# A change to a kernel

A Trainium2 kernel in raw Bass. Each change is traced through the code before it is run; then its result is given, and at the end why.

## The inputs

From the reference program:

~~~python
kernel_name = 'mk_vit_tower_cls_d1_tok_img768_r4_59e121'
~~~

The reference program's inputs, by name, type and shape:

~~~text
x: float32 [4, 3, 512, 192]
cls_tok: float32 [1, 1, 192]
L0_tok_freq_bands: float32 [6]
L0_tok_W: float32 [192, 6912]
L0_attn_norm1_w: float32 [192]
L0_attn_norm2_w: float32 [192]
L0_attn_wq: float32 [192, 512]
L0_attn_wk: float32 [192, 512]
L0_attn_wv: float32 [192, 192]
L0_attn_wo: float32 [192, 192]
L0_attn_bo: float32 [192]
L0_attn_u_param: float32 [8, 64]
L0_attn_v_param: float32 [8, 64]
L0_attn_w_pos: float32 [8, 64, 32]
L0_attn_w1: float32 [192, 384]
L0_attn_b1: float32 [384]
L0_attn_w2: float32 [384, 192]
L0_attn_b2: float32 [192]
L0_ffn_W1_w: float32 [192, 576]
L0_ffn_W1_b: float32 [576]
L0_ffn_W2_w: float32 [192, 192]
L0_ffn_W2_b: float32 [192]
L0_ffn_r_w: float32 [192, 8]
L0_ffn_r_b: float32 [8]
L0_ffn_fc_w: float32 [8, 192, 768]
L0_ffn_fc_b: float32 [8, 768]
L0_ffn_proj_w: float32 [8, 768, 192]
L0_ffn_proj_b: float32 [8, 192]
L0_ffn_ln1_w: float32 [192]
L0_ffn_ln1_b: float32 [192]
L0_ffn_ln2_w: float32 [192]
L0_ffn_ln2_b: float32 [192]
~~~

## The kernel

This version passes the check below. Parts that the changes do not touch are left out, as marked.

~~~python
from contextlib import ExitStack
import math
import numpy as np
import concourse.bass as bass
from concourse import mybir
ALU = mybir.AluOpType
ACT = mybir.ActivationFunctionType
AX = mybir.AxisListType
F32 = mybir.dt.float32
F32R = mybir.dt.float32r
BF16 = mybir.dt.bfloat16
U32 = mybir.dt.uint32
I32 = mybir.dt.int32
B = 4
N = 512
L = N + 1
D = 192
DC = D // 2
BANDS = 6
# ... lines 20 to 25 stand in the diff
TILES = [(t * TILE, min(TILE, L - t * TILE)) for t in range(5)]
NT = len(TILES)
WROWS = 112
H1, DK1, DV1, NPOS = 8, 64, 24, 32
REACH = 256
CHUNK, CHUNKS = 171, 3
POSW = (CHUNK - 1) * (CHUNKS - 1) + CHUNK
H2, DH2 = 12, 16
G4 = 4
VW = 32
FF1 = 2 * D
EXPERTS, TOPK, HID = 8, 2, 4 * D
HC = HID // 128
NO_SIGN = 0x7FFFFFFF
TWO_PI = 6.283185307179586
EPS = 1e-5
BIG = 1e30
GROUPS = [(c0, 2, f) for c0 in (0, 2) for f in range(BANDS)] + [(4, 1, j) for j in range(BANDS // 2)]
UNITS = [(c0 + i, f) for c0, n, f in GROUPS for i in range(n)]
NE = len(GROUPS)
NU = len(UNITS)
BLOCKS = ((0, 128), (128, 64))
# ... lines 48 to 51 left out
def embed_phase(nc, s):
    NF = 3
    sem = s.sem
# ... lines 55 to 57 left out
    consts_set, edges_set = sem("consts_set"), sem("edges_set")
    rounded, turn_done, aturn_done = sem("rounded"), sem("turn_done"), sem("aturn_done")
    sin_done, cos_done, feat_free, passed = sem("sin_done"), sem("cos_done"), sem("feat_free"), sem("turns_passed")
    w_hi, w_lo, hi_done, lo_done = sem("w_hi"), sem("w_lo"), sem("hi_done"), sem("feat_lo")
    pairs = [g for g in range(NE) if GROUPS[g][1] == 2]
    NPAIR = len(pairs)
    sums_done, tokens_done, stated, aggregated = sem("sums_done"), sem("tokens_done"), sem("stated"), sem("aggregated")
    rooted, inverted, y_ready, h1_ready = sem("rooted"), sem("inverted"), sem("y_ready"), sem("h1_ready")
    h1_flipped, h1_out, kept = sem("h1_flipped"), sem("h1_out"), sem("kept")
    cls_stated, cls_rooted, cls_rows, cls_flipped, cls_cols_set, cls_set = (
# ... lines 68 to 80 stand in the diff
        near = sb("near", [128, NF, 2, N], I32)
# ... lines 82 to 85 left out
        stats, mean_var = sb("stats", [128, 4, 6]), sb("mean_var", [128, 4, 2])
# ... lines 87 to 101 stand in the diff
        block = ctx.enter_context(nc.Block(no_gpsimd_drain=True))
# ... lines 103 to 108 stand in the diff
                    if g == max(0, GROUPS.index((c - c % 2, 2 if c < 4 else 1, 0)) - 3):
# ... lines 110 to 112 left out
                if g in pairs:
                    sp.dma_start(raw[:, g], s.d["tok_wT"][k0 + 2:k0 + 4].rearrange("k p n -> p k n")).then_inc(raw_in[g], 16)
                if g == 1:
                    sp.dma_start(s.ident[:, :], s.d["ident"]).then_inc(ident_in, 16)
                    sp.dma_start(norm1[:, :], s.d["norm1_cols"]).then_inc(cls_in, 16)
                    sp.dma_start(cls_row[:, 0, :], s.d["cls_row"]).then_inc(cls_in, 16)
                    sp.dma_start(b2_rows[:, :], s.d["m_b2_rows"]).then_inc(rows_in, 16)
# ... lines 120 to 125 stand in the diff
                    sp.dma_start(x[:, c, :], s.d["xT"][b, c]).then_inc(x_in[c], 16)
                    if b >= 2 and c == 1:
# ... lines 128 to 156 stand in the diff
                pool.wait_ge(tokens_done, b * 4 + 4)
                pool.wait_ge(kept, b * 16 + 16)
                pool.tensor_tensor(base[:, :, :], tokens[:, :, :], b2_rows[:, :].unsqueeze(1).broadcast_to([128, 4, D]), ALU.add).then_inc(base_set, 1)
        @block.vector
        def _(dve):
# ... lines 162 to 164 left out
            def whole(b, g, first):
                c0, n, f = GROUPS[g]
# ... lines 167 to 175 left out
            def reduce(b, g, first):
                c0, n, f = GROUPS[g]
# ... lines 178 to 212 left out
            def take_last_sums():
# ... lines 214 to 216 left out
                for m in range(4):
# ... lines 218 to 220 left out
                    dve.tensor_tensor(tokens[:, m, :], tokens[:, m, :], sums[m][:, D:2 * D], ALU.add).then_inc(tokens_done, 1)
# ... lines 222 to 225 left out
            def normalize_last():
# ... lines 227 to 230 left out
                dve.wait_ge(h1_flipped, i * 2 + 2)
# ... lines 232 to 239 stand in the diff
            def normalize(i):
# ... lines 241 to 244 left out
                for m in range(4):
                    dve.tensor_scalar(s.y[:, bass.ds(i, 1), m, :].rearrange("p b n -> p (b n)"), tokens[:, m, :], mean_var[:, m, 0:1], inv[:, 0, m:m + 1],
                                      ALU.subtract, ALU.mult).then_inc(y_ready, 1)
                dve.wait_ge(h1_flipped, i * 2 + 2)
# ... lines 249 to 254 stand in the diff
                dve.wait_ge(cls_stated, 1)
                dve.bn_aggr(cls_mean_var[:, :], cls_stats[:, :]).then_inc(cls_stated, 1)
            def cls_norm():
# ... lines 258 to 260 left out
                for k, row in enumerate((s.y_cls[:, :], cls_row[:, 1, :])):
                    dve.tensor_scalar(row, cls_row[:, 0, :], cls_mean_var[:, 0:1], cls_inv[:, k:k + 1],
# ... lines 263 to 268 stand in the diff
                        cls_norm()
                    reduce(b, g, first)
                    if g + 2 < NE:
                        whole(b, g + 2, first)
                    elif more:
                        whole(b + 1, g + 2 - NE, False)
                    absolute(b, g)
                    if g - 1 in pairs:
                        rest(b, g - 1)
                    if first and g in pairs:
                        split_weights(g)
                    if not first and g == 1:
# ... lines 281 to 302 stand in the diff
                n, r = GROUPS[g][1], g % NF
                act.wait_ge(turn_done, b * NE + g + 1)
                if g >= NF or not first:
                    act.wait_ge(feat_free, b * NE + g - NF + 1)
                act.activation(feat[:, r, 0, 0:n, :], turn[:, r, 0:n, :], ACT.Sin, scale=TWO_PI).then_inc(sin_done, 1)
                act.wait_ge(aturn_done, b * NE + g + 1)
                act.activation(feat[:, r, 1, 0:n, :], aturn[:, r, 0:n, :], ACT.Sin,
                               bias=half_pi[:, :], scale=-TWO_PI).then_inc(cos_done, 1)
            def split_weights(g):
                act.wait_ge(raw_in[g], 16)
                act.copy(w_parts[:, g, :, 0, :], raw[:, g]).then_inc(w_hi, 1)
            def first_parts(b, g):
# ... lines 315 to 317 left out
                act.copy(parts[:, r, 0], feat[:, r, :, 1, :]).then_inc(hi_done, 1)
            def take_roots(i):
                act.wait_ge(aggregated, i * 4 + 4)
                for k in range(2):
                    root = act.activation(roots[:, k, :], mean_var[:, :, 1], ACT.Sqrt, bias=eps[:, k:k + 1],
# ... lines 323 to 335 stand in the diff
                    for k in range(2):
                        root = act.activation(cls_roots[:, k:k + 1], cls_mean_var[:, 1:2], ACT.Sqrt, bias=eps[0:1, k:k + 1], scale=1.0 + EPS * k)
                    root.then_inc(cls_rooted, 1)
                group(0, g, True)
# ... lines 340 to 346 stand in the diff
                        first_parts(b, g)
                    if g == 3:
# ... lines 349 to 355 stand in the diff
            pe.sem_inc(h1_flipped, 2)
            def group(b, g, first):
# ... lines 358 to 395 left out
                else:
                    pe.wait_ge(sums_done, b * 4 + 4)
# ... lines 398 to 407 stand in the diff
            def last_groups(b):
# ... lines 409 to 417 left out
            def image(b, first, last=False):
                for g in range(NE - NF if last else NE):
                    group(b, g, first)
                    if not first and g == 6:
                        turn_h1(b - 1)
# ... lines 423 to 443 stand in the diff
    NG = H1 * NT
# ... lines 445 to 447 left out
    RT, MR, TT = 4, 5, LATE + 1
# ... lines 449 to 458 left out
    sem = lambda n: s.sem(f"a_{n}")
    (table_set, image_in, made, hi_done, prod_free, repeated_h, repeated_l, part1, rest1, part2, part3, stacked) = (
        sem("table_set"), sem("image_in"), sem("made"), sem("hi_done"),
        sem("prod_free"), sem("repeated_h"), sem("repeated_l"), sem("part1"), sem("rest1"), sem("part2"), sem("part3"),
        [sem(f"stacked{i}") for i in range(2)])
# ... lines 464 to 468 left out
    (total_inv, weighed, values_done, values_out, wo_done, image_done, pad_set) = (
        sem("total_inv"), sem("weighed"), sem("values_done"), sem("values_out"), sem("wo_done"), sem("image_done"),
        sem("pad_set"))
    PRODS = [("p", 0), ("p", 1), ("q", 0), ("k", 0), ("v", (0, 1)), ("v", (2, 3)), ("v", (4,))] + [
# ... lines 473 to 481 left out
    NP = len(PRODS)
    first_parts = lambda n: sum({"v": 0, "p": 1}.get(kind, 2) for kind, _ in PRODS[:n])
    NHI = first_parts(NP)
    with ExitStack() as ctx:
# ... lines 486 to 492 stand in the diff
        parts = sb("parts", [128, 2, 3, PADL], BF16)
        rest = sb("rest", [128, PADL])
        qpos = sb("qpos", [3 * NPOS, H1, PADL], BF16)
        pos = sb("pos", [TILE, RT, PADL])
        bias = sb("bias", [TILE, MR, PADL])
# ... lines 498 to 501 left out
        pairs = [(s.bank[2 * i], s.bank[2 * i + 1]) for i in range(4)]
        psum2 = lambda i, rows=128: s.psum[0:rows, 2 * i:2 * i + 2, 0:HALF]
        halves = lambda ap: ap.rearrange("p (w n) -> p w n", w=2)
# ... lines 505 to 513 left out
        def _(sp):
            def stack(i, hg):
                sp.wait_ge(part3, i * 2 + hg + 1)
                for j in range(G4):
                    for part in range(3):
                        sp.dma_start(qpos[NPOS * part:NPOS * part + NPOS, hg * G4 + j, :],
# ... lines 520 to 525 stand in the diff
                        if g >= RING:
                            sp.wait_ge(bias_in[(g - RING) % MR], 16 * (b * (NG // MR) + (g - RING) // MR + 1))
                            stand_alone(sp, passed)
                        if by_vector(g):
                            sp.wait_ge(pos_out_d, b * vector_parts(NG) + vector_parts(g + 1))
                        else:
                            sp.wait_ge(pos_out_a, b * scalar_parts(NG) + scalar_parts(g + 1))
                        sp.dma_start(s.shear[x, 0:r, L - 1 - REACH:L - 1 - REACH + L],
                                     pos[0:r, g % RT, 0:L]).then_inc(stored[x], 16)
                    if g >= LAG:
                        h = g - LAG
                        i0, r = TILES[h % NT]
                        x = h % RING
                        sp.wait_ge(stored[x], 16 * (b * (NG // RING) + h // RING + 1))
                        stand_alone(sp, passed)
                        if h >= MR:
                            sp.wait_ge(biased, b * NG + (h - MR) + 1)
                        row = s.shear.rearrange("x r c -> x (r c)")[x, L - 1 - i0:L - 1 - i0 + r * (s.PITCH - 1)]
                        sp.dma_start(bias[0:r, h % MR, 0:L],
                                     row.rearrange("(r c) -> r c", r=r)[:, 0:L]).then_inc(bias_in[h % MR], 16)
                if more:
                    stack(b + 1, 0)
                    stack(b + 1, 1)
                sp.wait_ge(biased, (b + 1) * NG)
                stand_alone(sp, passed)
# ... lines 551 to 556 left out
        def _(pool):
            pool.memset(bias[:, :, L:PADL], -BIG).then_inc(pad_set, 1)
            pool.memset(scores[:, :, PADL:NT * TILE], 0.0).then_inc(pad_set, 1)
# ... lines 560 to 565 stand in the diff
                stand_alone(pool, passed)
                pool.tensor_tensor(parts[:, p, 2, :], rest[:, :], parts[:, p, 1, :], ALU.subtract).then_inc(part3, 1)
            def image(b, more):
                for g in range(NG):
                    pool.wait_ge(total_inv, b * NG + g + 1)
                    stand_alone(pool, passed)
                    row = scores[0:TILES[g % NT][1], g % TT, 0:PADL]
                    pool.tensor_scalar(row, row, inv[0:TILES[g % NT][1], g % TT:g % TT + 1], 1.0, ALU.mult,
                                       ALU.mult).then_inc(weighed, 1)
                    if more and EARLY_TILES.get(g - 2) in (0, 1):
                        third_part(b + 1, EARLY_TILES[g - 2])
            third_part(0, 0)
            third_part(0, 1)
            with pool.Fori(0, B - 1) as b:
                image(b, True)
            image(B - 1, False)
        @block.tensor
# ... lines 583 to 602 stand in the diff
            def image(b, more):
# ... lines 604 to 611 left out
                def position(g):
                    h, t = divmod(g, NT)
                    i0, r = TILES[t]
# ... lines 615 to 652 left out
                def values(hg, w, jb, tiles):
# ... lines 654 to 661 left out
                    rows = TILES[jb][1]
# ... lines 663 to 669 left out
                def project(w):
                    pe.wait_ge(values_out, b * 4 + 2 + w + 1)
                    for j in range(2):
                        i0 = 1 + 128 * (2 * w + j)
                        for hg in range(2):
                            mm = pe.matmul(pairs[0][w][:, D * j:D * j + D], on[:, hg, i0:i0 + 128], wo[:, hg, :], start=hg == 0, stop=hg == 1)
                    mm.then_inc(wo_done, 1)
# ... lines 677 to 683 stand in the diff
                        pe.wait_ge(image_done, b * 2 + 2)
                    else:
                        pe.wait_ge(prod_free, b * NP + last_late(n, late_pair(n)) + 1)
# ... lines 687 to 690 left out
                def early_product(n, w):
# ... lines 692 to 697 stand in the diff
                    product(b + 1, n, early_pair(n, False), windows=(w,))
                for n in range(EARLY, NP):
# ... lines 700 to 732 left out
        def _(act):
            def take(i, n, pair, heads=(0, 1)):
                kind, p = PRODS[n]
                whole = psum2(pair)
                if kind == "v":
                    return
                act.wait_ge(made, i * NP + n + 1)
# ... lines 740 to 750 stand in the diff
                    for e in range(2):
                        h = 2 * p + e
                        act.wait_ge(hi_done, i * NHI + first_parts(n) + e + 1)
                        act.copy(kh[DK1:128, h, 0:PADL], kh[0:DK1, h, 0:PADL].bitcast(F32)).then_inc(repeated_h, 1)
            def second_part(i, p):
                act.wait_ge(rest1, i * 2 + p + 1)
                act.copy(parts[:, p, 1, :], rest[:, :]).then_inc(part2, 1)
            def image(b, more):
# ... lines 759 to 764 left out
                def put(g):
                    i0, r = TILES[g % NT]
# ... lines 767 to 769 left out
                    src = s.psum[0:TILE, 6, 0:3 * TILE].rearrange("p (j n) -> p j n", j=3)[:, :, 0:r]
# ... lines 771 to 815 left out
# ... lines 816 to 822 stand in the diff
                    second_part(0, PRODS[n][1])
                repeat(0, n)
            with act.Fori(0, B - 1) as b:
# ... lines 826 to 828 left out
            act.activation(s.idle[:, :], s.ident[:, 0:1], ACT.Sqrt)
# ... lines 830 to 838 stand in the diff
                dve.wait_ge(made, i * NP + n + 1)
# ... lines 840 to 846 stand in the diff
                    if p:
# ... lines 848 to 854 stand in the diff
                    for e in range(2):
                        h = 2 * p + e
# ... lines 857 to 864 stand in the diff
                        out.then_inc(prod_free, 1)
                        return
                    dve.wait_ge(s.lo_done, i * H1 + 2 * p + 2)
                    dve.sem_inc(prod_free, 1)
            def repeat(i, n):
                kind, p = PRODS[n]
                if kind == "k":
                    dve.wait_ge(s.lo_done, i * H1 + 2 * p + 2)
                    for e in range(2):
                        h = 2 * p + e
                        dve.tensor_copy(kl[DK1:128, h, 0:PADL], kl[0:DK1, h, 0:PADL].bitcast(F32)).then_inc(repeated_l, 1)
            def image(b, more):
# ... lines 877 to 882 left out
                def add_bias(g):
                    i0, r = TILES[g % NT]
# ... lines 885 to 912 left out
                for g in range(NG):
# ... lines 914 to 921 left out
                    if g >= 1:
# ... lines 923 to 930 stand in the diff
                if more:
# ... lines 932 to 934 left out
                for w in range(2):
                    dve.wait_ge(wo_done, b * 2 + w + 1)
# ... lines 937 to 943 stand in the diff
            with dve.Fori(0, B - 1) as b:
                image(b, True)
            image(B - 1, False)
def token_statistics(dve, s, b, c, stated, aggregated):
    n = BLOCKS[c][1]
    for half in range(2):
        dve.bn_stats(s.stats[0:n, c, half, :], s.yT[0:n, c, b, HALF * half:HALF * half + HALF - half]).then_inc(stated, 1)
    dve.wait_ge(stated, 4 * b + 2 * c + 2)
    dve.bn_aggr(s.mean_var[0:n, c, b, :], s.stats[0:n, c, :, :].rearrange("p a n -> p (a n)")).then_inc(aggregated, 1)
class GlobalNorm:
    def __init__(self, nc, s, ctx, tag, weight, bias):
        sem = lambda n: s.sem(f"{tag}_{n}")
        sb = lambda n, sh: ctx.enter_context(nc.sbuf_tensor(f"{tag}_{n}", sh, F32))
        self.s, self.weight, self.bias = s, weight, bias
# ... lines 958 to 963 left out
        self.scale, self.shift = sb("scale", [128, 2]), sb("shift", [128, 2])
# ... lines 965 to 967 left out
        for c, (_, n) in enumerate(BLOCKS):
# ... lines 969 to 971 left out
        for c, (_, n) in enumerate(BLOCKS):
# ... lines 973 to 999 left out
def tail_phase(nc, s):
    sem = lambda n: s.sem(f"t_{n}")
# ... lines 1002 to 1022 left out
    MC, DA = FF1 // 128, D + 1
# ... lines 1024 to 1027 left out
        sb = lambda n, sh, dt=F32: ctx.enter_context(nc.sbuf_tensor(f"t_{n}", sh, dt))
# ... lines 1029 to 1034 left out
        whole, hidden = sb("whole", [128, 2, MC, N // 2]), sb("hidden", [128, 2, 2, MC, N // 2], F32R)
# ... lines 1036 to 1044 left out
        rows, last_row = sb("rows", [128, B, 4, D]), sb("last_row", [1, B, D])
# ... lines 1046 to 1058 left out
        bank = s.bank
# ... lines 1060 to 1674 left out
def experts_phase(nc, s):
    sem = lambda n: s.sem(f"e_{n}")
# ... lines 1677 to 1689 left out
    GB = 3
    WIDE = HALF + 1
    PASSES, ITEMS = B * TOPK, B * TOPK * HC
    HALVES = (slice(0, HID // 2), slice(HID // 2, HID))
# ... lines 1694 to 1696 left out
        first, rest = signals
# ... lines 1698 to 1701 left out
        sb = lambda n, sh, dt=F32: ctx.enter_context(nc.sbuf_tensor(f"e_{n}", sh, dt))
        norm = GlobalNorm(nc, s, ctx, "g1", s.ln1_w, s.ln1_b)
        ones = sb("ones", [1, 128])
        mean = sb("mean", [128, 2, B])
        score, top = sb("score", [1, B, EXPERTS]), sb("top", [1, B, 8])
        index = sb("index", [1, B * 8], U32)
# ... lines 1708 to 1714 left out
        whole = sb("whole", [128, GB, PADL])
        hidden = sb("hidden", [128, 2, HC, PADL + 2], F32R)
        psum2 = lambda pair: s.psum[:, pair[0]:pair[0] + 2, 0:HALF]
        halves = lambda ap: ap.rearrange("p (w n) -> p w n", w=2)
# ... lines 1719 to 2014 left out
def output_phase(nc, s):
    sem = lambda n: s.sem(f"o_{n}")
# ... lines 2017 to 2019 left out
    with ExitStack() as ctx:
# ... lines 2021 to 2045 left out
        def _(pe):
            norm.tensor(pe)
            for n, (b, w) in enumerate(where):
# ... lines 2049 to 2052 left out
                for i in range(2):
                    i0 = 1 + 256 * w + 128 * i
# ... lines 2055 to 2061 left out
        def _(act):
            norm.scalar(act)
            act.wait_ge(norm.shifted, 1)
            for b in range(B):
                act.activation(s.yT[:, 0, b, :], s.yT[:, 0, b, :], ACT.Identity, bias=norm.shift[:, 0:1],
                               scale=norm.scale[:, 0:1]).then_inc(normed_a, 1)
            store(act, range(1, 2 * B, 2))
        @block.sync
        def _(sp):
            store(sp, range(0, 2 * B, 2))
# ... lines 2072 to 2085 stand in the diff
        s.d, s.out = d, d["out"]
        sb = lambda n, sh, dt=F32: ctx.enter_context(nc.sbuf_tensor(n, sh, dt))
# ... lines 2088 to 2095 left out
        s.sem = semaphore
        s.psum = ctx.enter_context(nc.psum_tensor("psum", [128, 8, 512], F32))
        s.bank = [s.psum[:, i, :] for i in range(8)]
        s.ident = sb("ident", [128, 128])
        s.RING, s.PITCH = 20, 2 * L
        s.shear = nc.dram_tensor("shear", [s.RING, TILE + 1, s.PITCH], F32).ap()
# ... lines 2102 to 2115 stand in the diff
        s.yT = sb("yT", [128, 2, B, PADL])
# ... lines 2117 to 2124 left out
def position_table():
# ... lines 2126 to 2131 left out
    whole = np.concatenate([near, near * np.sign(d)])
# ... lines 2133 to 2138 left out
def layouts(i):
# ... lines 2140 to 2159 left out
    a["tok_wT"] = wT.reshape(2 * NU, 128, D)
# ... lines 2161 to 2183 stand in the diff
    wo[0, 0, DV1] = np.asarray(i["L0_attn_bo"])
    a["a_wo"] = wo.reshape(2, 128, D).transpose(1, 0, 2)
# ... lines 2186 to 2197 left out
    w2[:, :, :D] = np.asarray(i["L0_ffn_W2_w"]).reshape(2, DC, D).transpose(1, 0, 2)
    a["c_w2"] = w2
# ... lines 2200 to 2208 stand in the diff
    for n in ("ln1_w", "ln1_b", "ln2_w", "ln2_b"):
# ... lines 2210 to 2216 left out
    a["ident"] = np.eye(128, dtype=f32)
    return {k: np.ascontiguousarray(v) for k, v in a.items()}
# ... lines 2219 to 2225 stand in the diff
        d[name] = nc.dram_tensor(f"in_{name}_dram", a.shape, mybir.dt.from_np(a.dtype), kind="ExternalInput").ap()
    d["out"] = nc.dram_tensor("out_0_dram", (B, L, D), F32, kind="ExternalOutput").ap()
# ... lines 2228 to 2230 left out
~~~

## The check

Each version is built for the chip and then run in the instruction-level simulator with its race detector on. The run must end, and the outputs must be finite and agree with the reference within bounds. A version can fail by a data race, a semaphore race, a deadlock, NaN or inf, wrong values, a read of memory that it has not written, or a refusal by the build. The simulator fills memory that was never written with NaN and refuses most reads of bytes that still belong to an earlier tile. The race detector takes semaphore waits and drains, with what follows from them, as order. Queue order serves between TensorE's matmuls and transposes, except in the row-tile case below; on another engine it does not order a compute instruction's write after an earlier compute instruction's read, whatever the distance. It also counts as data races, when nothing orders them, two engines on one PSUM bank and 32-partition quadrant, reads included; two matmuls from different row tiles of one tiling mode into one bank and quadrant; and two Pool instructions in which different Q7 cores both read or both write the same 16 partitions, the cores being counted from each operand's start partition. A wait on an engine's compute instruction covers its earlier compute instructions. Most reads of SBUF or PSUM bytes last written under another tensor's name are refused, padding included.

## Change 1, to the kernel above

~~~diff
--- before.py
+++ after.py
@@ -20,6 +20,7 @@
 XK = 3 * D
 PADL = L + 1
 HALF = PADL // 2
+PADX = PADL + 2
 WINS = 2 * B
 TOK = B * PADL
 TILE = 112
@@ -68,13 +69,20 @@
         sem("cls_stated"), sem("cls_rooted"), sem("cls_rows"), sem("cls_flipped"), sem("cls_cols_set"), sem("cls_set"))
     attn_in, merge_in, merged, merged_out = sem("attn_in"), sem("merge_in"), sem("merged"), sem("merged_out")
     rows_in, base_set = sem("rows_in"), sem("base_set")
+    h1_hi, h1_stored, x_first_in, attn_raw_in, attn_hi, attn_lo, merged_hi = (
+        sem("h1_hi"), sem("h1_stored"), sem("x_first_in"), sem("attn_raw_in"), sem("attn_hi"), sem("attn_lo"), sem("merged_hi"))
     last_group = [max(g for g, (c0, n, _) in enumerate(GROUPS) if c0 <= c < c0 + n) for c in range(5)]
     first_unit = [sum(n for _, n, _ in GROUPS[:g]) for g in range(NE)]
     with ExitStack() as ctx:
         sb = lambda n, sh, dt=F32: ctx.enter_context(nc.sbuf_tensor(n, sh, dt))
+        sb("place_rest", [128, 12 * 2 * D - 3 * PADX])
+        place = s.place
+        raw = place[:, :].rearrange("p (g j n) -> p g j n", g=NPAIR, j=2)
+        raw_q, raw_k = (place[:, 2 * H1 * DK1 * i:2 * H1 * DK1 * (i + 1)].rearrange("p (c n) -> p c n", c=2) for i in range(2))
+        raw_v = place[:, 4 * H1 * DK1:4 * H1 * DK1 + 2 * H1 * DV1].rearrange("p (c n) -> p c n", c=2)
         x = sb("x", [128, 5, N])
         w = sb("w", [128, 2 * NE, D])
-        raw = s.place.rearrange("p (g j n) -> p g j n", g=NPAIR, j=2)
+        h1x = sb("h1x", [128, 3, PADX], F32R)
         feat = sb("feat", [128, NF, 2, 2, N])
         w_parts = sb("w_parts", [128, NPAIR, 2, 2, D], F32R)
         parts = sb("parts", [128, NF, 2, 2, N], F32R)
@@ -87,15 +95,16 @@
         roots, inv = sb("roots", [128, 2, 4]), sb("inv", [128, 2, 4])
         half_pi, eps = sb("half_pi", [128, 1]), sb("eps", [128, 2])
         freq = sb("freq", [128, NU])
-        norm1 = sb("norm1", [DC, 2])
+        norm1 = sb("norm1", [128, 2])
         cls_row = sb("cls_row", [1, 2, D])
         cls_stats, cls_mean_var = sb("cls_stats", [1, 6]), sb("cls_mean_var", [1, 2])
         cls_roots, cls_inv = sb("cls_roots", [1, 2]), sb("cls_inv", [1, 2])
-        cls_col = sb("cls_col", [DC, 2])
+        cls_col = sb("cls_col", [128, 2])
         zero = sb("zero", [TILE, s.PITCH // 6])
         merge_flat = x.rearrange("p c n -> p (c n)")[0:DK1]
-        wqT = merge_flat[:, 0:H1 * 2 * (DC + 1)].rearrange("p (h c m) -> p h c m", h=H1, c=2)
-        wpos = merge_flat[:, H1 * 2 * (DC + 1):H1 * (2 * (DC + 1) + NPOS)].rearrange("p (h n) -> p h n", h=H1)
+        wqT = merge_flat[:, 0:H1 * 2 * 128].rearrange("p (h c m) -> p h c m", h=H1, c=2)
+        wpos = merge_flat[:, H1 * 2 * 128:H1 * (2 * 128 + NPOS)].rearrange("p (h n) -> p h n", h=H1)
+        vT = merge_flat[:, H1 * (2 * 128 + NPOS):H1 * (2 * 128 + NPOS) + H1]
         sums = [s.bank[i] for i in range(4)]
         flip = [s.bank[4 + i] for i in range(2)]
         cls_flip = s.bank[6]
@@ -103,6 +112,7 @@
         @block.sync
         def _(sp):
             sp.sem_inc(kept, 16)
+            sp.sem_inc(h1_stored, 16)
             sp.dma_start(freq[:, :], s.d["freq_cols"]).then_inc(freq_in, 16)
             for g in range(NE):
                 for c in range(5):
@@ -120,6 +130,12 @@
             def keep(b):
                 sp.wait_ge(base_set, b + 2)
                 sp.dma_start(s.h_kept[:, b], base[:, :, :]).then_inc(kept, 16)
+            def keep_h1(b):
+                sp.wait_ge(h1_out, b * 2 + 4)
+                if b == 0:
+                    sp.wait_ge(cls_set, 4)
+                    sp.wait_ge(edges_set, 2)
+                sp.dma_start(s.h1_kept[b], h1x[:, :, :].bitcast(F32)).then_inc(h1_stored, 16)
             for b in range(1, B):
                 for c in range(5):
                     sp.wait_ge(turn_done, b * NE - NE + last_group[c] + 1)
@@ -128,29 +144,38 @@
                         keep(b - 2)
                 if b == 1:
                     sp.wait_ge(w_lo, NPAIR)
-                    for dst, src in ((s.wq, "a_wq"), (s.wk, "a_wk"), (s.wv, "a_wv"), (s.wo, "a_wo"), (s.m_w2, "m_w2"), (s.m_w1, "m_w1"),
-                                     (s.raw_table, "a_table")):
+                    for dst, src in ((raw_q, "a_wq"), (raw_k, "a_wk"), (raw_v, "a_wv")):
+                        sp.dma_start(dst, s.d[src]).then_inc(attn_raw_in, 16)
+                    for dst, src in ((s.wo[:, :, :], "a_wo"), (s.m_w2, "m_w2"), (s.m_w1, "m_w1"), (s.raw_table, "a_table"),
+                                     (s.u_cols[:, :], "a_u_cols")):
                         sp.dma_start(dst, s.d[src]).then_inc(attn_in, 16)
-            sp.wait_ge(edges_set, 3)
+                else:
+                    keep_h1(b - 2)
+            sp.wait_ge(edges_set, 1)
             for r in range(s.RING):
                 sp.dma_start(s.shear[r, 0:TILE].rearrange("r (a c) -> r a c", a=6),
                              zero[:, :].unsqueeze(1).broadcast_to([TILE, 6, s.PITCH // 6])).then_inc(zeroed, 16)
             keep(B - 2)
+            sp.wait_ge(attn_lo, 3)
+            sp.dma_start(s.x[:, :, :].bitcast(F32), s.h1_kept[0]).then_inc(x_first_in, 16)
             sp.wait_ge(turn_done, B * NE)
             sp.dma_start(wqT, s.d["a_wqT"]).then_inc(merge_in, 16)
             sp.dma_start(wpos, s.d["a_wpos"]).then_inc(merge_in, 16)
+            sp.dma_start(vT, s.d["a_vT"]).then_inc(merge_in, 16)
+            keep_h1(B - 2)
             keep(B - 1)
-            sp.wait_ge(attn_in, 16 * 7)
+            keep_h1(B - 1)
+            sp.wait_ge(x_first_in, 16)
+            sp.wait_ge(h1_stored, 16 * B + 16)
+            sp.wait_ge(attn_in, 16 * 5)
             sp.wait_ge(zeroed, 16 * s.RING)
             sp.wait_ge(kept, 16 * B + 16)
         @block.gpsimd
         def _(pool):
             pool.memset(zero[:, :], 0.0).then_inc(edges_set, 1)
             pool.wait_ge(edges_set, 1)
-            pool.memset(s.h1T[DC:DC + 1, :, :, :], 1.0).then_inc(edges_set, 1)
+            pool.memset(h1x[:, :, L:PADX].bitcast(F32), 0.0).then_inc(edges_set, 1)
             pool.wait_ge(edges_set, 2)
-            pool.memset(s.h1T[0:DC, :, :, L:PADL], 0.0).then_inc(edges_set, 1)
-            pool.wait_ge(edges_set, 3)
             pool.sem_inc(base_set, 1)
             pool.wait_ge(rows_in, 16)
             for b in range(B):
@@ -232,8 +257,9 @@
                 for m in range(4):
                     dve.tensor_scalar(h1_tok[:, m, :], tokens[:, m, :], mean_var[:, m, 0:1], inv[:, 1, m:m + 1],
                                       ALU.subtract, ALU.mult).then_inc(h1_ready, 1)
-                dve.wait_ge(merged, 1)
-                dve.tensor_copy(s.wqpos[:, :, :], s.psum[0:DC + 1, 0:2, 0:H1 * NPOS]).then_inc(merged_out, 1)
+                dve.wait_ge(merged_hi, 1)
+                dve.tensor_tensor(s.wqpos[:, 1], s.psum[:, 0:2, 0:H1 * NPOS], s.wqpos[:, 0].bitcast(F32), ALU.subtract).then_inc(merged_out, 1)
+                dve.tensor_copy(s.v_cols[:, :], s.bank[2][:, 0:2]).then_inc(merged_out, 1)
                 for m in range(4):
                     dve.tensor_scalar(s.y[:, i, m, :], tokens[:, m, :], mean_var[:, m, 0:1], inv[:, 0, m:m + 1],
                                       ALU.subtract, ALU.mult).then_inc(y_ready, 1)
@@ -249,6 +275,17 @@
                 for m in range(4):
                     dve.tensor_scalar(h1_tok[:, m, :], tokens[:, m, :], mean_var[:, m, 0:1], inv[:, 1, m:m + 1],
                                       ALU.subtract, ALU.mult).then_inc(h1_ready, 1)
+            def rest_h1(i):
+                dve.wait_ge(h1_hi, i * 2 + 1)
+                dve.scalar_tensor_tensor(out=h1x[:, 1, 1:L], in0=flip[0], scalar=norm1[:, 0:1], in1=h1x[:, 0, 1:L].bitcast(F32),
+                                         op0=ALU.mult, op1=ALU.subtract).then_inc(h1_out, 1)
+                dve.wait_ge(h1_hi, i * 2 + 2)
+                dve.scalar_tensor_tensor(out=h1x[64:128, 2, 1:L], in0=flip[1][0:64, :], scalar=norm1[0:64, 1:2],
+                                         in1=h1x[0:64, 2, 1:L].bitcast(F32), op0=ALU.mult, op1=ALU.subtract).then_inc(h1_out, 1)
+            def rest_attn(n):
+                dve.wait_ge(attn_hi, n + 1)
+                raw_part, parts_of = ((raw_q, s.wq), (raw_k, s.wk), (raw_v, s.wv))[n]
+                dve.tensor_tensor(parts_of[:, 1], raw_part, parts_of[:, 0].bitcast(F32), ALU.subtract).then_inc(attn_lo, 1)
             def cls_statistics():
                 dve.wait_ge(cls_in, 32)
                 dve.bn_stats(cls_stats[:, :], cls_row[:, 0, :]).then_inc(cls_stated, 1)
@@ -263,6 +300,10 @@
                                       ALU.subtract, ALU.mult).then_inc(cls_rows, 1)
             def image(b, first=False, more=True):
                 for g in range(NE):
+                    if not first and g == 12:
+                        rest_h1(b - 1)
+                    if not more and g in (6, 8, 10):
+                        rest_attn((6, 8, 10).index(g))
                     if first and g == 4:
                         cls_statistics()
                     if first and g == 8:
@@ -281,22 +322,29 @@
                         take_sums(b - 1)
                     if not first and g == 4:
                         normalize(b - 1)
+            dve.sem_inc(h1_out, 2)
             dve.wait_ge(freq_in, 16)
             whole(0, 0, True)
             whole(0, 1, True)
             image(0, first=True)
             dve.wait_ge(cls_flipped, 1)
-            dve.tensor_copy(cls_col[:, :], cls_flip[0:DC, 0:2]).then_inc(cls_cols_set, 1)
-            dve.wait_ge(cls_cols_set, 1)
-            for c in range(2):
-                dve.tensor_scalar(s.h1T[0:DC, c, :, 0:1], cls_col[:, c:c + 1].unsqueeze(2).broadcast_to([DC, B, 1]), norm1[:, c:c + 1],
-                                  None, ALU.mult).then_inc(cls_set, 1)
+            dve.tensor_copy(cls_col[:, 0:1], cls_flip[:, 0:1]).then_inc(cls_cols_set, 1)
+            dve.tensor_copy(cls_col[0:64, 1:2], cls_flip[0:64, 1:2]).then_inc(cls_cols_set, 1)
+            dve.wait_ge(cls_cols_set, 2)
+            dve.tensor_scalar(h1x[:, 0, 0:1], cls_col[:, 0:1], norm1[:, 0:1], None, ALU.mult).then_inc(cls_set, 1)
+            dve.tensor_scalar(h1x[0:64, 2, 0:1], cls_col[0:64, 1:2], norm1[0:64, 1:2], None, ALU.mult).then_inc(cls_set, 1)
             dve.wait_ge(cls_set, 2)
+            dve.scalar_tensor_tensor(out=h1x[:, 1, 0:1], in0=cls_col[:, 0:1], scalar=norm1[:, 0:1], in1=h1x[:, 0, 0:1].bitcast(F32),
+                                     op0=ALU.mult, op1=ALU.subtract).then_inc(cls_set, 1)
+            dve.scalar_tensor_tensor(out=h1x[64:128, 2, 0:1], in0=cls_col[0:64, 1:2], scalar=norm1[0:64, 1:2],
+                                     in1=h1x[0:64, 2, 0:1].bitcast(F32), op0=ALU.mult, op1=ALU.subtract).then_inc(cls_set, 1)
+            dve.wait_ge(cls_set, 4)
             with dve.Fori(1, B - 1) as b:
                 image(b)
             image(B - 1, more=False)
             take_last_sums()
             normalize_last()
+            rest_h1(B - 1)
         @block.scalar
         def _(act):
             def group(b, g, first):
@@ -323,13 +371,16 @@
                                           scale=1.0 + EPS * k)
                 root.then_inc(rooted, 1)
             def take_h1(i):
-                for c in range(2):
+                act.wait_ge(h1_stored, i * 16 + 16)
+                for c, (_, rows) in enumerate(BLOCKS):
                     act.wait_ge(h1_flipped, i * 2 + 2 + c + 1)
-                    act.activation(s.h1T[0:DC, c, bass.ds(i, 1), 1:L].rearrange("p b n -> p (b n)"), flip[c][0:DC, :], ACT.Copy,
-                                   scale=norm1[:, c:c + 1]).then_inc(h1_out, 1)
+                    act.activation(h1x[0:rows, 2 * c, 1:L], flip[c][0:rows, :], ACT.Copy, scale=norm1[0:rows, c:c + 1]).then_inc(h1_hi, 1)
+            def split_attn(n):
+                act.wait_ge(attn_raw_in, 48)
+                raw_part, parts_of = ((raw_q, s.wq), (raw_k, s.wk), (raw_v, s.wv))[n]
+                act.copy(parts_of[:, 0], raw_part).then_inc(attn_hi, 1)
             act.wait_ge(consts_set, 3)
             act.sem_inc(rooted, 1)
-            act.sem_inc(h1_out, 2)
             for g in range(NE):
                 if g == 6:
                     act.wait_ge(cls_stated, 2)
@@ -340,7 +391,7 @@
                 if g in pairs:
                     split_weights(g)
                     first_parts(0, g)
-            with act.Fori(1, B) as b:
+            def image(b, last):
                 for g in range(NE):
                     group(b, g, False)
                     if g in pairs:
@@ -349,7 +400,14 @@
                         take_roots(b - 1)
                     if g == 10:
                         take_h1(b - 1)
+                    if last and g in (4, 6, 8):
+                        split_attn((4, 6, 8).index(g))
+            with act.Fori(1, B - 1) as b:
+                image(b, False)
+            image(B - 1, True)
             take_roots(B - 1)
+            act.wait_ge(merged, 1)
+            act.copy(s.wqpos[:, 0], s.psum[:, 0:2, 0:H1 * NPOS]).then_inc(merged_hi, 1)
             take_h1(B - 1)
         @block.tensor
         def _(pe):
@@ -398,10 +456,11 @@
                     pe.sem_inc(feat_free, 1)
             def turn_over(i, src, out, ready, flipped, free, freed):
                 pe.wait_ge(free, freed)
-                for c in range(2):
+                for c, (c0, rows) in enumerate(BLOCKS):
                     for m in range(4):
-                        pe.wait_ge(ready, i * 4 + m + 1)
-                        mm = pe.transpose(out[c][0:DC, 128 * m:128 * m + 128], src[:, m, DC * c:DC * c + DC], s.ident[:, :])
+                        if c == 0:
+                            pe.wait_ge(ready, i * 4 + m + 1)
+                        mm = pe.transpose(out[c][0:rows, 128 * m:128 * m + 128], src[:, m, c0:c0 + rows], s.ident[:, :])
                     mm.then_inc(flipped, 1)
             def turn_h1(i):
                 turn_over(i, h1_tok, flip, h1_ready, h1_flipped, h1_out, i * 2 + 2)
@@ -423,21 +482,24 @@
                     if first and g == 10:
                         pe.wait_ge(ident_in, 16)
                         pe.wait_ge(cls_rows, 2)
-                        for c in range(2):
-                            mm = pe.transpose(cls_flip[0:DC, c:c + 1], cls_row[:, 1, DC * c:DC * c + DC], s.ident[0:1, 0:1])
+                        for c, (c0, rows) in enumerate(BLOCKS):
+                            mm = pe.transpose(cls_flip[0:rows, c:c + 1], cls_row[:, 1, c0:c0 + rows], s.ident[0:1, 0:1])
                         mm.then_inc(cls_flipped, 1)
             image(0, True)
-            pe.wait_ge(cls_cols_set, 1)
+            pe.wait_ge(cls_cols_set, 2)
             with pe.Fori(1, B - 1) as b:
                 image(b, False)
             image(B - 1, False, last=True)
             last_groups(B - 1)
-            pe.wait_ge(merge_in, 32)
+            pe.wait_ge(merge_in, 48)
             pe.wait_ge(tokens_done, 4 * B)
             for c in range(2):
                 for h in range(H1):
-                    mm = pe.matmul(s.bank[c][0:DC + 1, NPOS * h:NPOS * h + NPOS], wqT[:, h, c, :], wpos[:, h, :],
-                                   start=True, stop=True)
+                    pe.matmul(s.bank[c][:, NPOS * h:NPOS * h + NPOS], wqT[:, h, c, :], wpos[:, h, :], start=True, stop=True)
+            for h in range(H1):
+                r = NPOS * (h % G4)
+                mm = pe.matmul(s.bank[2][r:r + NPOS, h // G4:h // G4 + 1], wpos[:, h, :], vT[:, h:h + 1], start=True, stop=True,
+                               skip_group_check=True)
             mm.then_inc(merged, 1)
             turn_h1(B - 1)
 def attention_phase(nc, s):
@@ -486,7 +548,6 @@
         sb = lambda n, sh, dt=F32: ctx.enter_context(nc.sbuf_tensor(f"a_{n}", sh, dt))
         wq, wk, wv, wqpos, wo = s.wq, s.wk, s.wv, s.wqpos, s.wo
         table = sb("table", [3 * NPOS, POSW + 1], BF16)
-        h1 = sb("h1", [DC + 1, 2, PADL])
         v = sb("v", [TILE, NT, H1 * VW])
         q = sb("q", [128, H1, PADL], F32R)
         kh, kl = sb("kh", [128, H1, PADL + 2], F32R), sb("kl", [128, H1, PADL + 2], F32R)
@@ -520,6 +581,9 @@
                                      parts[NPOS * j:NPOS * j + NPOS, hg, part, :]).then_inc(stacked[hg], 16)
             def image(b, more):
                 for g in range(NG + LAG):
+                    if more and g == 8:
+                        sp.wait_ge(made, b * NP + NP)
+                        sp.dma_start(s.x[:, :, :].bitcast(F32), s.h1_kept[bass.ds(b + 1, 1)].rearrange("b p c n -> p (b c) n")).then_inc(image_in, 16)
                     if g < NG:
                         i0, r = TILES[g % NT]
                         x = g % RING
@@ -560,6 +624,9 @@
             pool.memset(kh[:, :, PADL:PADL + 2].bitcast(F32), 0.0).then_inc(pad_set, 1)
             pool.memset(kl[:, :, PADL:PADL + 2].bitcast(F32), 0.0).then_inc(pad_set, 1)
             pool.memset(probsT[:, :, :, L:PADL], 1.0).then_inc(pad_set, 1)
+            pool.memset(v[:, :, :], 0.0).then_inc(pad_set, 1)
+            pool.wait_ge(pad_set, 6)
+            pool.memset(v[:, :, DV1:DV1 + 1], 1.0).then_inc(pad_set, 1)
             def third_part(i, p):
                 pool.wait_ge(rest1, i * 2 + p + 1)
                 pool.wait_ge(part2, i * 2 + p + 1)
@@ -583,20 +650,17 @@
         def _(pe):
             def product(i, n, pair, between=lambda w: None, windows=(0, 1)):
                 kind, p = PRODS[n]
+                wt = {"p": wqpos, "q": wq, "k": wk, "v": wv}[kind]
                 for w in windows:
                     out = pairs[pair][w]
-                    for c in range(2):
-                        rows = DC + c
-                        if kind == "v":
-                            if w < len(p):
+                    if kind != "v" or w < len(p):
+                        for t, (weight, c, part) in enumerate(((0, 0, 0), (0, 0, 1), (1, 0, 0), (0, 1, 2), (1, 1, 2))):
+                            if kind == "v":
                                 i0, r = TILES[p[w]]
-                                mm = pe.matmul(out[0:r, 0:H1 * VW], h1[0:rows, c, i0:i0 + r], wv[0:rows, c, :],
-                                               start=c == 0, stop=c == 1)
-                        else:
-                            wt = {"p": wqpos, "q": wq, "k": wk}[kind]
-                            x = s.h1T[0:rows, c, bass.ds(i, 1), w * HALF:w * HALF + HALF].rearrange("p b n -> p (b n)")
-                            mm = pe.matmul(out[:, 0:HALF], wt[0:rows, c, 128 * p:128 * p + 128], x,
-                                           start=c == 0, stop=c == 1)
+                                mm = pe.matmul(out[0:r, 0:H1 * DV1], s.x[:, part, i0:i0 + r], wt[:, weight, c, :], start=t == 0, stop=t == 4)
+                            else:
+                                mm = pe.matmul(out[:, 0:HALF + 1], wt[:, weight, c, 128 * p:128 * p + 128],
+                                               s.x[:, part, w * HALF:w * HALF + HALF + 1], start=t == 0, stop=t == 4)
                     if w:
                         mm.then_inc(made, 1)
                     between(w)
@@ -677,7 +741,6 @@
                 def late_product(n):
                     if n == EARLY:
                         pe.wait_ge(prod_free, EARLY)
-                        pe.wait_ge(image_in, b + 1)
                     elif late_pair(n) == 2:
                         wait_position_out(AHEAD)
                     elif last_late(n, late_pair(n)) is None:
@@ -692,6 +755,7 @@
                     if w == 0 and n:
                         pe.wait_ge(prod_free, b * NP + NP + n)
                     elif w == 0:
+                        pe.wait_ge(image_in, b * 16 + 16)
                         wait_position_out(NG)
                     elif n == 0:
                         pe.wait_ge(values_out, b * 4 + 2)
@@ -740,11 +804,15 @@
                 if kind == "p":
                     if not isinstance(i, int):
                         act.wait_ge(stacked[p], 16 * 3 * G4 * i)
-                    act.copy(halves(parts[:, p, 0, :]), whole).then_inc(hi_done, 1)
+                    act.activation(halves(parts[:, p, 0, :]), whole, ACT.Identity, bias=s.v_cols[:, p:p + 1]).then_inc(hi_done, 1)
                     return
                 for e in heads:
-                    dst = (q if kind == "q" else kh)[0:DK1, 2 * p + e, 0:PADL]
-                    act.copy(halves(dst), whole[DK1 * e:DK1 * e + DK1]).then_inc(hi_done, 1)
+                    h = 2 * p + e
+                    dst, src = (q if kind == "q" else kh)[0:DK1, h, 0:PADL], whole[DK1 * e:DK1 * e + DK1]
+                    if kind == "q":
+                        act.activation(halves(dst), src, ACT.Identity, bias=s.u_cols[DK1 * e:DK1 * e + DK1, h:h + 1]).then_inc(hi_done, 1)
+                    else:
+                        act.copy(halves(dst), src).then_inc(hi_done, 1)
             def repeat(i, n):
                 kind, p = PRODS[n]
                 if kind == "k":
@@ -816,7 +884,7 @@
                 values_copy(1, 1)
                 act.wait_ge(values_out, b * 4 + 3)
                 act.copy(s.on_cls[:, :, bass.ds(b, 1)], on[:, :, 0:1]).then_inc(cls_kept, 1)
-            act.wait_ge(pad_set, 5)
+            act.wait_ge(pad_set, 7)
             for n in range(EARLY):
                 take(0, n, early_pair(n, True))
                 if PRODS[n][0] == "p":
@@ -830,9 +898,7 @@
         @block.vector
         def _(dve):
             dve.tensor_copy(table[:, :], s.raw_table).then_inc(table_set, 1)
-            dve.wait_ge(pad_set, 5)
-            def load_image(i):
-                dve.tensor_copy(h1[:, :, :], s.h1T[:, :, bass.ds(i, 1), :].rearrange("p c b n -> p c (b n)")).then_inc(image_in, 1)
+            dve.wait_ge(pad_set, 7)
             def take(i, n, pair):
                 kind, p = PRODS[n]
                 whole = psum2(pair)
@@ -840,7 +906,8 @@
                 if kind == "v":
                     for w, t in enumerate(p):
                         r = TILES[t][1]
-                        out = dve.tensor_copy(v[0:r, t, :], pairs[pair][w][0:r, 0:H1 * VW])
+                        out = dve.tensor_copy(v[0:r, t, :].rearrange("p (h n) -> p h n", h=H1)[:, :, 0:DV1],
+                                              pairs[pair][w][0:r, 0:H1 * DV1].rearrange("p (h n) -> p h n", h=H1))
                     out.then_inc(prod_free, 1)
                 elif kind == "p":
                     dve.wait_ge(hi_done, i * NHI + first_parts(n) + 1)
@@ -848,7 +915,8 @@
                         dve.wait_ge(part3, i * 2 + p)
                     elif not isinstance(i, int):
                         dve.wait_ge(part3, i * 2)
-                    dve.tensor_tensor(halves(rest[:, :]), whole, halves(parts[:, p, 0, :]), ALU.subtract).then_inc(rest1, 1)
+                    dve.scalar_tensor_tensor(out=halves(rest[:, :]), in0=whole, scalar=s.v_cols[:, p:p + 1], in1=halves(parts[:, p, 0, :]),
+                                             op0=ALU.add, op1=ALU.subtract).then_inc(rest1, 1)
                     dve.wait_ge(rest1, i * 2 + p + 1)
                     dve.sem_inc(prod_free, 1)
                 else:
@@ -857,8 +925,12 @@
                         dve.wait_ge(hi_done, i * NHI + first_parts(n) + e + 1)
                         first = (q if kind == "q" else kh)[0:DK1, h, 0:PADL]
                         second = q[DK1:128, h, 0:PADL] if kind == "q" else kl[0:DK1, h, 0:PADL]
-                        out = dve.tensor_tensor(halves(second), whole[DK1 * e:DK1 * e + DK1],
-                                                halves(first.bitcast(F32)), ALU.subtract)
+                        src = whole[DK1 * e:DK1 * e + DK1]
+                        if kind == "q":
+                            out = dve.scalar_tensor_tensor(out=halves(second), in0=src, scalar=s.u_cols[DK1 * e:DK1 * e + DK1, h:h + 1],
+                                                           in1=halves(first.bitcast(F32)), op0=ALU.add, op1=ALU.subtract)
+                        else:
+                            out = dve.tensor_tensor(halves(second), src, halves(first.bitcast(F32)), ALU.subtract)
                         if kind == "k":
                             out.then_inc(s.lo_done, 1)
                     if kind == "q":
@@ -923,8 +995,6 @@
                         invert(g - 1)
                     if more and g - 2 in EARLY_TILES:
                         take(b + 1, EARLY_TILES[g - 2], 2)
-                    if more and g == 29:
-                        load_image(b + 1)
                 invert(NG - 1)
                 put(NG - 3)
                 put(NG - 2)
@@ -937,7 +1007,6 @@
                     stand_alone(dve, passed)
                     y = s.y[:, bass.ds(b, 1), 2 * w:2 * w + 2, :].rearrange("p b m n -> p (b m) n")
                     dve.tensor_tensor(y, pairs[0][w][:, 0:2 * D].rearrange("p (m n) -> p m n", m=2), y, ALU.add).then_inc(image_done, 1)
-            load_image(0)
             for n in range(EARLY):
                 take(0, n, early_pair(n, True))
                 repeat(0, n)
@@ -2072,14 +2141,6 @@
             sp.wait_ge(cls_summed, 1)
             sp.dma_start(s.out[:, 0, :], s.h_cls[:, :]).then_inc(stored, 16)
             sp.wait_ge(stored, 16 * (2 * B + 1))
-def carve(flat):
-    taken = [0]
-    def room(rows, *shape):
-        start = taken[0]
-        taken[0] += math.prod(shape)
-        part = flat[0:rows, start:taken[0]]
-        return part.rearrange("p (a b) -> p a b", a=shape[0]) if len(shape) == 2 else part
-    return room
 def program(nc, d):
     with ExitStack() as ctx:
         s = Shared()
@@ -2102,14 +2163,16 @@
         s.h_kept = nc.dram_tensor("h_kept", [128, B, 4, D], F32).ap()
         s.lo_done = s.sem("lo_done")
         s.y, s.y_cls, s.on_cls = sb("y", [128, B, 4, D]), sb("y_cls", [1, D]), sb("on_cls", [128, 2, B])
-        s.h1T_place = sb("h1T", [128, 2, B, PADL])
-        s.h1T = s.h1T_place[0:DC + 1]
+        s.h1_kept = nc.dram_tensor("h1_kept", [B, 128, 3, PADX], F32).ap()
         s.m_w1, s.idle = sb("m_w1", [WROWS, 2, FF1])[:, :, :], sb("idle", [128, 1])
-        s.place = sb("place", [128, 12 * 2 * D])
-        room = carve(s.place)
-        s.wq, s.wk, s.wv = room(WROWS, 2, H1 * DK1), room(WROWS, 2, H1 * DK1), room(WROWS, 2, H1 * VW)
-        s.wqpos, s.wo = room(DC + 1, 2, H1 * NPOS), room(128, 2, D)
-        s.raw_table, s.m_w2 = room(3 * NPOS, POSW + 1), room(128, FF1 // 128, D)
+        s.wq, s.wk = sb("wq", [128, 2, 2, H1 * DK1], F32R), sb("wk", [128, 2, 2, H1 * DK1], F32R)
+        s.wv, s.wqpos = sb("wv", [128, 2, 2, H1 * DV1], F32R), sb("wqpos", [128, 2, 2, H1 * NPOS], F32R)
+        s.u_cols, s.v_cols = sb("u_cols", [128, H1]), sb("v_cols", [128, 2])
+        s.wo, s.raw_table = sb("wo", [128, 2, D]), sb("raw_table", [3 * NPOS, POSW + 1])[:, :]
+        s.m_w2 = sb("m_w2", [128, FF1 // 128, D])[:, :, :]
+        with nc.sbuf_tensor("place", [128, 12 * 2 * D], F32) as s.place:
+            pass
+        s.x = sb("x_now", [128, 3, PADX], F32R)
         embed_phase(nc, s)
         attention_phase(nc, s)
         free_semaphores()
@@ -2161,23 +2224,21 @@
     a["freq_cols"] = freq
     a["cls_row"] = np.asarray(i["cls_tok"]).reshape(1, D)
     cols = lambda k: np.asarray(i[k]).reshape(2, DC).T
-    a["norm1_cols"] = cols("L0_attn_norm1_w")
+    def repeated(k):
+        k = np.asarray(k, f32)
+        return np.stack([k[:128], np.concatenate([k[128:], k[128:]])], axis=1)
+    a["norm1_cols"] = repeated(i["L0_attn_norm1_w"])
     def with_row(k, row, m):
         t = np.zeros((WROWS, 2, m), f32)
         t[:DC] = np.asarray(k).reshape(2, DC, m).transpose(1, 0, 2)
         t[DC, 1] = row
         return t
-    a["a_wq"] = with_row(i["L0_attn_wq"], np.asarray(i["L0_attn_u_param"]).ravel(), H1 * DK1)
-    a["a_wk"] = with_row(i["L0_attn_wk"], 0, H1 * DK1)
-    wv = np.zeros((D, H1, VW), f32)
-    wv[:, :, :DV1] = np.asarray(i["L0_attn_wv"]).reshape(D, H1, DV1)
-    ones = np.zeros((H1, VW), f32)
-    ones[0, DV1] = 1
-    a["a_wv"] = with_row(wv.reshape(D, H1 * VW), ones.ravel(), H1 * VW)
-    wqT = np.zeros((DK1, H1, 2, DC + 1), f32)
-    wqT[:, :, :, :DC] = np.asarray(i["L0_attn_wq"]).reshape(2, DC, H1, DK1).transpose(3, 2, 0, 1)
-    wqT[:, :, 1, DC] = np.asarray(i["L0_attn_v_param"]).T
-    a["a_wqT"] = wqT
+    for n in ("wq", "wk", "wv"):
+        a["a_" + n] = repeated(i["L0_attn_" + n])
+    a["a_u_cols"] = np.tile(np.asarray(i["L0_attn_u_param"]).T, (2, 1))
+    wqT = np.asarray(i["L0_attn_wq"]).reshape(D, H1, DK1).transpose(2, 1, 0)
+    a["a_wqT"] = np.stack([wqT[:, :, :128], np.concatenate([wqT[:, :, 128:], wqT[:, :, 128:]], axis=2)], axis=2)
+    a["a_vT"] = np.asarray(i["L0_attn_v_param"]).T
     a["a_wpos"] = np.asarray(i["L0_attn_w_pos"]).transpose(1, 0, 2)
     wo = np.zeros((2, G4, VW, D), f32)
     wo[:, :, :DV1] = np.asarray(i["L0_attn_wo"]).reshape(2, G4, DV1, D)
@@ -2200,9 +2261,6 @@
     def blocks(k):
         k = np.asarray(k, f32)
         return np.stack([k[:128], np.concatenate([k[128:], np.zeros_like(k[128:])])], axis=1)
-    def repeated(k):
-        k = np.asarray(k, f32)
-        return np.stack([k[:128], np.concatenate([k[128:], k[128:]])], axis=1)
     a["c_b2"] = blocks(i["L0_ffn_W2_b"])
     head = np.arange(DC) // DH2
     a["c_mask"] = np.where(head[:, None] == head[None], 0, -BIG).astype(f32)
@@ -2219,7 +2277,7 @@
 def kernel(**inputs):
     import concourse.bacc as bacc
     from concourse.bass_utils import run_bass_kernel_spmd
-    nc = bacc.Bacc("TRN2", target_bir_lowering=False, num_devices=1)
+    nc = bacc.Bacc("TRN2", target_bir_lowering=False, num_devices=1, dynamic_dma_scratch_size=1024)
     arrays, d = {}, {}
     for name, a in layouts(inputs).items():
         arrays[f"in_{name}_dram"] = a
~~~

### Trace

1. The diff in order.
 - Constants: `PADX` = 516.
 - Embed setup: seven semaphores; `place` becomes a view beside `place_rest`; adds `raw_q/k/v`, `h1x` and `vT`; `norm1` and `cls_col` become 128 rows.
 - Embed SP: `keep_h1`, raw weight loads, `s.x` load, `vT` load. Pool: edge memsets of `h1x`.
 - Embed DVE: `wqpos` low part, `v_cols`, `rest_h1`, `rest_attn`, class columns. ACT: `take_h1`, `split_attn`, loop split, `wqpos` high part. PE: 128/64 block transposes, merges into banks 0-2.
 - Attention: `h1` is gone; products are five F32R matmuls; SP reloads `s.x`; Pool zeroes `v`; `take` adds `u_cols` and `v_cols`; `load_image` is removed.
 - Program: separate weight tensors, `h1_kept`, `x_now`; host layouts; DMA scratch size 1024.

2. Allocation. `s.place` is 4608 words = 18432 bytes, released at once; `x_now` takes 3*516*4 = 6192 bytes and `place_rest` 3060*4 = 12240. The sum is 18432, so the view's bytes stay reserved in embed if allocation is stack-like. `raw_q/k/v` end at word 1024+1024+384 = 2432. The permanent part swaps 34880 bytes for about 35670; embed grows by 18432 and the scratch shrinks. Embed's total includes left-out tensors and cannot be formed.

3. Does the first `s.x` load overwrite raw weights still in use, or read `h1_kept[0]` early? It follows `sp.wait_ge(attn_lo, 3)`. The third `attn_lo` follows DVE's read of `raw_v`, behind `attn_hi` 3 from ACT in image 3 at g=8. ACT passed `take_h1(1)` in image 2, which waited `h1_stored` 32 = 16 initial + the full `keep_h1(0)`. Both orders hold.

4. `h1x` cycle. `h1_out` starts at 2; `rest_h1(0)` makes 4, which `keep_h1(0)` awaits. `take_h1(1)` awaits `h1_stored` 32, `take_h1(2)` 48, `take_h1(3)` 64. One store is in flight at a time, since the next store needs `h1_out` from the next take. SP at b=2 issues image 2's x loads, then `keep_h1(0)`, whose producer ran in image 1 at g=12. For the last, `keep_h1(2)` needs `h1_out` 8 from image 3 g=12, behind nothing that waits for `take_h1(3)`. No cycle.

5. `h1x` bytes: column 0 by the four `cls_set` writes, 1:513 by ACT and DVE, 513:516 by Pool. Rows 64:128 of part 2 come from `rest_h1` and the fourth class write. `keep_h1(0)` waits `cls_set` 4 and `edges_set` 2. Every byte stored has a writer.

6. Could ACT and DVE meet in a flip bank? ACT reads `flip[0]`, increments `h1_hi`, then reads `flip[1]`; DVE reads `flip[0]` after that increment and `flip[1]` after the second. PE rewrites only after `h1_out`. Closed.

7. Merge. `vT` ends at word 8*(256+32)+8 = 2312 of 2560. Banks 0 and 1 are read by ACT after `merged`, then by DVE after `merged_hi`. Bank 2 gets 32-row outputs at partitions 0/32/64/96, all with contraction rows 0:64: column tiles, not different row tiles. `h1_ready` is incremented before DVE waits `merged_hi`, and `merged` precedes `turn_h1(B-1)`, so there is no cycle.

8. ACT/DVE weight splits: ACT at g=4, 6, 8 supplies DVE at g=6, 8, 10. ACT g=8 needs `turn_done` 9 of that image, available when DVE starts g=10, and `feat_free` for group 5, whose rest was made at iteration 6. Closed.

9. Product values: terms are hi·hi, hi·lo, lo·hi for the first 128 rows, then the hi and lo weights on part 2, which stacks hi over lo against repeated weight rows. All 192 rows are covered. Window 1 reads columns 257:515 of 516, and output width 258 fits a bank. `u_cols` and `v_cols` replace the old extra row.

10. Attention reload: SP at g=8 waits `made >= b*NP + NP`, which counts all of image b's products, so writing `s.x` is ordered. PE awaits `b*16 + 16` before the next early product: b=0 gives 16, b=2 gives 48, matching one DMA per image. Whether the late products all precede PE's need for SP's g=8 rests on left-out lines; the printed loop shows no need. The `(b c)` merge over a size-one `b` has the same form as `s.y`'s `(b m)` view, whose strides 4D and D with m=2 also would not merge otherwise.

11. `pad_set`: bias, scores, kh, kl, probsT, v make 6; Pool waits 6 before the ones memset, making 7; both consumers wait 7. `v` copies touch only columns 0:24 of each head, so the ones survive.

12. Are the new DVE operands in `take` legal? For "p", `scalar=s.v_cols[:, p:p+1]` starts at partition 0 and `parts` also at 0. In `rest_h1`, `norm1[0:64]` and `h1x[0:64]` both start at 0. For "q", the instruction is `dve.scalar_tensor_tensor(... in0=src, scalar=s.u_cols[DK1 * e:DK1 * e + DK1, h:h + 1], in1=halves(first.bitcast(F32)) ...)`, with `first = q[0:DK1, h, 0:PADL]`. At e=0: scalar at 0, in1 at 0. At e=1: `src` is PSUM partition 64, the scalar is SBUF partition 64, in1 is SBUF partition 0.

13. The Trainium skill's VectorE page says the compiler back end compares start partitions of all SBUF inputs of `scalar_tensor_tensor`, pointer scalar included, and refuses the instruction (NCC_IBIR297) when they differ. The scalar and in1 are both SBUF, starting at 64 and 0. The old `tensor_tensor` had only one SBUF input, so it never met this rule. The ACT form `act.activation(..., bias=s.u_cols[64:128, ...])` has its bias alongside a PSUM source at 64 and is not in that list.

14. Weighing: semaphores, lifetimes and values close on the printed lines, apart from the unseen late-product schedule and embed's unseen space. The mismatch in step 12 is present in every q product at e=1, on every schedule, and is met before any run. Forecast: the build refuses the kernel.

Verdict before the run: the build refuses it (chance of passing: 35 in 100).

### Result

The version passed the check.

## Why change 1 passed

A near version read memory that it had not written, or went out of bounds:

~~~text
RuntimeError: Attempt to read data for sbuf tensor a_x (id: 51) accessed memory that's potentially conflicting with
  - x_first (line 78, 
~~~

From that version to this one:

~~~diff
--- before.py
+++ after.py
@@ -76,8 +76,7 @@
     with ExitStack() as ctx:
         sb = lambda n, sh, dt=F32: ctx.enter_context(nc.sbuf_tensor(n, sh, dt))
-        with nc.sbuf_tensor("x_first", [128, 3, PADX], F32) as x_first:
-            pass
-        place = sb("place", [128, 12 * 2 * D])
-        raw = place.rearrange("p (g j n) -> p g j n", g=NPAIR, j=2)
+        sb("place_rest", [128, 12 * 2 * D - 3 * PADX])
+        place = s.place
+        raw = place[:, :].rearrange("p (g j n) -> p g j n", g=NPAIR, j=2)
         raw_q, raw_k = (place[:, 2 * H1 * DK1 * i:2 * H1 * DK1 * (i + 1)].rearrange("p (c n) -> p c n", c=2) for i in range(2))
         raw_v = place[:, 4 * H1 * DK1:4 * H1 * DK1 + 2 * H1 * DV1].rearrange("p (c n) -> p c n", c=2)
@@ -159,5 +158,5 @@
             keep(B - 2)
             sp.wait_ge(attn_lo, 3)
-            sp.dma_start(x_first[:, :, :], s.h1_kept[0]).then_inc(x_first_in, 16)
+            sp.dma_start(s.x[:, :, :].bitcast(F32), s.h1_kept[0]).then_inc(x_first_in, 16)
             sp.wait_ge(turn_done, B * NE)
             sp.dma_start(wqT, s.d["a_wqT"]).then_inc(merge_in, 16)
@@ -549,7 +548,4 @@
         sb = lambda n, sh, dt=F32: ctx.enter_context(nc.sbuf_tensor(f"a_{n}", sh, dt))
         wq, wk, wv, wqpos, wo = s.wq, s.wk, s.wv, s.wqpos, s.wo
-        with nc.sbuf_tensor("a_x_in", [128, 3, PADX], F32) as x_place:
-            pass
-        x = sb("x", [128, 3, PADX], F32R)
         table = sb("table", [3 * NPOS, POSW + 1], BF16)
         v = sb("v", [TILE, NT, H1 * VW])
@@ -588,5 +584,5 @@
                     if more and g == 8:
                         sp.wait_ge(made, b * NP + NP)
-                        sp.dma_start(x_place[:, :, :], s.h1_kept[bass.ds(b + 1, 1)].rearrange("b p c n -> p (b c) n")).then_inc(image_in, 16)
+                        sp.dma_start(s.x[:, :, :].bitcast(F32), s.h1_kept[bass.ds(b + 1, 1)].rearrange("b p c n -> p (b c) n")).then_inc(image_in, 16)
                     if g < NG:
                         i0, r = TILES[g % NT]
@@ -662,8 +658,8 @@
                             if kind == "v":
                                 i0, r = TILES[p[w]]
-                                mm = pe.matmul(out[0:r, 0:H1 * DV1], x[:, part, i0:i0 + r], wt[:, weight, c, :], start=t == 0, stop=t == 4)
+                                mm = pe.matmul(out[0:r, 0:H1 * DV1], s.x[:, part, i0:i0 + r], wt[:, weight, c, :], start=t == 0, stop=t == 4)
                             else:
                                 mm = pe.matmul(out[:, 0:HALF + 1], wt[:, weight, c, 128 * p:128 * p + 128],
-                                               x[:, part, w * HALF:w * HALF + HALF + 1], start=t == 0, stop=t == 4)
+                                               s.x[:, part, w * HALF:w * HALF + HALF + 1], start=t == 0, stop=t == 4)
                     if w:
                         mm.then_inc(made, 1)
@@ -2175,4 +2171,7 @@
         s.wo, s.raw_table = sb("wo", [128, 2, D]), sb("raw_table", [3 * NPOS, POSW + 1])[:, :]
         s.m_w2 = sb("m_w2", [128, FF1 // 128, D])[:, :, :]
+        with nc.sbuf_tensor("place", [128, 12 * 2 * D], F32) as s.place:
+            pass
+        s.x = sb("x_now", [128, 3, PADX], F32R)
         embed_phase(nc, s)
         attention_phase(nc, s)
~~~

It holds because one name covers every access to the live activations. `s.x = sb("x_now", [128, 3, PADX], F32R)` is filled by `sp.dma_start(s.x[:, :, :].bitcast(F32), s.h1_kept[0])`, refilled by the `h1_kept[bass.ds(b + 1, 1)]` load, and read by the matmuls as `s.x[:, part, ...]`. The deciding rule, given in the check's description, refuses most reads of SBUF or PSUM bytes last written under another tensor's name.

The near version wrote image 0 through `x_first` and read it through `x` (tensor `a_x`). Its message names `a_x` and `x_first`. Its later loads went through `x_place`, also another name; the message does not show that pair, so the same refusal there is likely.

The overlap moved to `place` and `x_now`. `place` is released before `s.x` is allocated, and `place_rest` reserves the remainder: 6192 + 12240 = 18432 bytes. Token weights and `raw_q`, `raw_k`, `raw_v` are written and read as `place`. `sp.wait_ge(attn_lo, 3)` stands before the first `s.x` write, so no raw read follows it. `sp.wait_ge(x_first_in, 16)` makes embed wait for the load to land, and `sp.wait_ge(made, b * NP + NP)` guards each reload.

On a chip. No chip run of this version is shown, and a pass in the simulator leaves that open.

The trace in hindsight. Step 13 sank the forecast. Step 12 had rightly found, for `scalar=s.u_cols[DK1 * e:DK1 * e + DK1, h:h + 1]` at e=1, SBUF partition 64 against `in1` at partition 0; step 13 went on as if this check's build enforced NCC_IBIR297. The Trainium skill's VectorE page attributes that refusal to the compiler back end; the check accepted the instruction, so its build did not apply that refusal here. The page's hang rule needs two SBUF tensor inputs. Here `in0=src` is PSUM and `u_cols` is a pointer scalar, so only `in1` counts and the instruction is not an A. That separation was available before the run. Step 14 then turned a mismatch that is present on every schedule into a forecast of refusal by this build.

Steps 2 and 3 checked the size and timing of the `place`/`x_now` overlap correctly, but no step asked under which name `s.x` and the raw views are written and read, which is where the near version failed. The remaining counts, such as `h1_stored` 32, 48, 64 and `pad_set` 7, stand.

To carry over. When a change lets one SBUF tensor reuse another's bytes across phases, check that each read uses the name of the last write and that the old name's last read is waited for. Keep a refusal that a page attributes to the compiler back end apart from what this check's build is seen to enforce.
